# A change to a kernel

A Trainium2 kernel in raw Bass. Each change is traced through the code before it is run; then its result is given, and at the end why.

## The inputs

From the reference program:

~~~python
kernel_name = 'mk_hybrid_d1_jaxref_r8_0aa94e'
~~~

The reference program's inputs, by name, type and shape:

~~~text
L0_attn_a_x: float32 [4, 512, 256]
L0_attn_a_wq_down: float32 [192, 256]
L0_attn_a_wq_up: float32 [2048, 192]
L0_attn_a_wq_rope: float32 [1024, 192]
L0_attn_a_q_norm_w: float32 [192]
L0_attn_a_wkv_down: float32 [64, 256]
L0_attn_a_kv_norm_w: float32 [64]
L0_attn_a_wkv_up: float32 [4096, 64]
L0_attn_a_wk_rope: float32 [64, 256]
L0_attn_a_wo: float32 [256, 2048]
L0_attn_b_W_in: float32 [256, 256]
L0_attn_b_W_out: float32 [256, 256]
L0_attn_b_log_A: float32 [32, 8]
L0_attn_b_W_dt: float32 [32, 256]
L0_attn_b_b_dt: float32 [32]
L0_ffn_lut: float32 [16]
L0_ffn_gate_idx: int32 [688, 256]
L0_ffn_up_idx: int32 [688, 256]
L0_ffn_down_idx: int32 [256, 688]
~~~

## The kernel

This version passes the check below. Parts that the changes do not touch are left out, as marked.

~~~python
import concourse.bass as bass
from concourse import mybir
from contextlib import ExitStack
F32 = mybir.dt.float32
F32R = mybir.dt.float32r
BF16 = mybir.dt.bfloat16
I32 = mybir.dt.int32
ALU = mybir.AluOpType
ACT = mybir.ActivationFunctionType
P = 128
BATCH, SEQ, DIM = 4, 512, 256
TB = SEQ // P
CK = DIM // P
HEADS, NOPE, ROPE, DV = 16, 128, 64, 128
QR, KR = 192, 64
QB = QR - P
DOWN = QR + KR + ROPE
G = 4
UNITS = TB * (HEADS // G)
BLOCKS = (HEADS // G) * TB * (TB + 1) // 2
INTER = 688
FT = INTER // P
TAIL = INTER - FT * P
UP0 = 64
GT = 2 * FT + 1
GW = 2 * FT * P + UP0 + TAIL
LUT = 16
SM_SCALE = float(NOPE + ROPE) ** -0.5
LN_EPS, RMS_EPS = 1e-5, 1e-6
BIG = 1e30
# ... lines 31 to 36 stand in the diff
    return n // (HEADS // G)
def blocks_before(n):
    if n < 0:
        return blocks_before(UNITS + n) - blocks_before(UNITS)
    return sum(tile_of(m) + 1 for m in range(n))
def on_dve(n, h):
    return tile_of(n % UNITS) == TB - 1 and h == G - 1
def by_dve(n, k=0):
    whole, rest = divmod(n, UNITS)
    in_batch = [on_dve(m, h) for m in range(UNITS) for h in range(G)]
    return whole * sum(in_batch) + sum(in_batch[:G * rest + k])
def by_act(n, k=0):
    return G * n + k - by_dve(n, k)
def step_of(b, nb, step, n, *k):
    if 0 <= n < UNITS:
        step(b, n, *k)
    elif n >= UNITS and nb is not None:
        step(nb, n - UNITS, *k)
def ahead(s, b, nb):
    u, m = (s, b + 1) if s < UNITS + 4 else (s - UNITS, BATCH + 1 if nb is None else nb + 1)
    return (u, m) if m <= BATCH else (-1, None)
def token_count(b, k):
    return 1 + 14 * b + k - 4 * (b - (k == 0)) if b else 1 + k
def free_after(e, sem, count):
    if not (isinstance(count, int) and count <= 0):
        e.wait_ge(sem, count)
class Arena:
    def __init__(self, nc, start, size):
        self.nc, self.at, self.end = nc, start, start + size
    def __call__(self, name, shape, dt):
        n = 2 if dt == BF16 else 4
        for s in shape[1:]:
            n *= s
        t = self.nc.alloc_sbuf_tensor_at(name, shape, dt, offset=self.at)
        self.at += (n + 31) // 32 * 32
        assert self.at <= self.end, (name, self.at, self.end)
        return t
def build(nc, x_in, wq_down, wq_up, wq_rope, q_norm_w, wkv_down, kv_norm_w, wkv_up, wk_rope, wo,
          w_in, w_out, log_a, w_dt, b_dt, lut_in, gate_idx, up_idx, down_idx,
          c_ident, c_mask, c_cos, c_sin, out):
    ctx = ExitStack()
    with ctx:
# ... lines 79 to 82 left out
        w_gu = keep("w_gu", [P, GT, DIM], F32)
        w_dn = keep("w_dn", [P, CK * INTER], F32)
        raw_gu = nc.alloc_sbuf_tensor_at("raw_gu", [P, GT, DIM], I32, offset=keep.at - 4 * (GT * DIM + CK * INTER))
        raw_dn = nc.alloc_sbuf_tensor_at("raw_dn", [P, CK, INTER], I32, offset=keep.at - 4 * CK * INTER)
# ... lines 87 to 91 left out
        cos2 = keep("cos2", [P, TB, ROPE], F32)
        sin2 = keep("sin2", [P, TB, ROPE], F32)
        mask = keep("mask", [P, TB * P], F32)
        ident = keep("ident", [P, P], F32)
        lut = keep("lut", [P, LUT], F32)
        qn_a = keep("qn_a", [P, 1], F32)
        qn_b = keep("qn_b", [P, 1], F32)
        kvn = keep("kvn", [P, KR], F32)
# ... lines 100 to 111 left out
        AT_COLS = BATCH * TB
# ... lines 113 to 128 left out
        wa_hi = r1("wa_hi", [P, HEADS, 2, KR], F32R)
        wa_lo = r1("wa_lo", [P, HEADS, 2, KR], F32R)
        wb_hi = r1("wb_hi", [P, HEADS, 2, KR], F32R)
        wb_lo = r1("wb_lo", [P, HEADS, 2, KR], F32R)
# ... lines 133 to 149 left out
        k_rot = r2("k_rot", [P, TB, ROPE], F32)
# ... lines 151 to 155 left out
        v_hl = r2("v_hl", [P, 2, TB, 2, KR], F32R)
        prep_at = r2.at
        q_tok = r2("q_tok", [P, 2, G, P], F32)
        q_rot = r2("q_rot", [P, G, ROPE], F32)
# ... lines 160 to 162 left out
        late_at = r2.at
        pt_hi = r2("pt_hi", [P, 2, G, P], F32R)
        pt_lo = r2("pt_lo", [P, 2, G, P], F32R)
        o_a = r2("o_a", [P, 2, G, P], F32R)
        o_b = r2("o_b", [P, 2, G, P], F32R)
        r2f = Arena(nc, r2_at, r2_size)
        st_hi = r2f("st_hi", [P, CK, SEQ], F32R)
        st_lo = r2f("st_lo", [P, CK, SEQ], F32R)
        silu = r2f("silu", [P, 2, SEQ], F32)
        h_f = r2f("h_f", [P, 2, SEQ], F32)
        xp = r2f("xp", [P, CK, SEQ], F32)
        sp = r2f("sp", [P, CK, SEQ], F32)
        dts = r2f("dts", [P, CK, SEQ], F32)
        decay = r2f("decay", [P, CK, SEQ], F32)
        ys = r2f("ys", [P, CK, SEQ], F32)
        y_hi = r2f("y_hi", [P, CK, SEQ], F32R)
        y_lo = r2f("y_lo", [P, CK, SEQ], F32R)
        wdt_t = r2f("wdt_t", [P, CK, DIM], F32)
        ssm_nat = nc.alloc_sbuf_tensor_at("ssm_nat", [P, 3, CK, DIM], F32, offset=r2_at)
        r2p = Arena(nc, prep_at, late_at - prep_at)
        dn_nat = r2p("dn_nat", [P, 5, DIM], F32)
        wqr = r2p("wqr", [P, HEADS // 2, QR + QB], F32)
        wkn = r2p("wkn", [P, HEADS, KR], F32)
        wv2 = nc.alloc_sbuf_tensor_at("wv2", [P, HEADS, 2, KR], F32, offset=late_at - 4 * G * SEQ)
        wo_t = nc.alloc_sbuf_tensor_at("wo_t", [P, HEADS, DIM], F32, offset=late_at)
        GC = GT * DIM // 8
        hot = nc.alloc_sbuf_tensor_at("hot", [P, GC], F32, offset=lut_at)
        total = nc.alloc_sbuf_tensor_at("total", [P, GC], F32, offset=lut_at + 4 * GC)
        GU_CHUNKS, DN_CHUNKS = GT * DIM // GC, -(-CK * INTER // GC)
        bank = [nc.alloc_psum_tensor(f"bank{i}", [P, 512], F32) for i in range(8)]
        def sem(name):
            return ctx.enter_context(nc.semaphore(name))
        x_in_s = [sem(f"x_in{b}") for b in range(BATCH)]
        const_in, bias_in, ident_in, tables_in = sem("const_in"), sem("bias_in"), sem("ident_in"), sem("tables_in")
        dnat_in, ssm_in, wkn_in, wv_in, wqr_in, wo_in = (
            sem(n) for n in ("dnat_in", "ssm_in", "wkn_in", "wv_in", "wqr_in", "wo_in"))
        wqu_in = [sem(f"wqu_in{k}") for k in range(2)]
        gu_in, dn_in = sem("gu_in"), sem("dn_in")
        consts = sem("consts")
        pads = sem("pads")
        a_exp, a_ready = sem("a_exp"), sem("a_ready")
# ... lines 204 to 209 stand in the diff
        at_bn, at_agg, at_ref = sem("at_bn"), sem("at_agg"), sem("at_ref")
        at_root = sem("at_root")
        wo_b_in = sem("wo_b_in")
        xt_mm, xt_hi_s, xt_lo_s = sem("xt_mm"), sem("xt_hi_s"), sem("xt_lo_s")
        dp_mm, dp_cp, sq, rms_ref, tok = (
# ... lines 215 to 221 stand in the diff
        pt_mm, pt_hi_s, pt_lo_s, pv_mm = sem("pt_mm"), sem("pt_hi_s"), sem("pt_lo_s"), sem("pv_mm")
        o_hi_s, o_lo_s, y_mm = sem("o_hi_s"), sem("o_lo_s"), sem("y_mm")
        o_dup = [sem(f"o_dup{k}") for k in range(2)]
        x_add, f_add, s_add = sem("x_add"), sem("f_add"), sem("s_add")
        gu_mm, silu_s, hf_s, hhi_s, hlo_s, dn_mm = (
            sem(n) for n in ("gu_mm", "silu_s", "hf_s", "hhi_s", "hlo_s", "dn_mm"))
        xp_mm, xp_cp, dt_mm, so_mm = sem("xp_mm"), sem("xp_cp"), sem("dt_mm"), sem("so_mm")
        sp_act, sp_relu, dt_sum, dec_s, scan_s = (
            sem(n) for n in ("sp_act", "sp_relu", "dt_sum", "dec_s", "scan_s"))
        y_hi_s, y_lo_s = sem("y_hi_s"), sem("y_lo_s")
        stored = sem("stored")
        block = ctx.enter_context(nc.Block())
        def t_down(c):
            def pe(e, o):
                for r, rows in ((0, P), (1, P), (2, ROPE)):
                    last = nc.tensor.transpose(o[:, r * P:r * P + rows], dn_nat[0:rows, r, c * P:(c + 1) * P],
                                               ident[0:rows, 0:rows])
                return last
            def act(e, o):
                return nc.scalar.copy(down_hi[:, c, :], o[:, 0:DOWN])
            def dve(e, o):
                return nc.vector.tensor_tensor(down_lo[:, c, :], o[:, 0:DOWN], down_hi[:, c, :], ALU.subtract)
            return pe, act, dve
        def split_scaled(o, hi, lo, s):
            def act(e, b):
                return nc.scalar.activation(hi, o(b), ACT.Copy, scale=s[:, 0:1])
            def dve(e, b):
                return nc.vector.scalar_tensor_tensor(out=lo, in0=o(b), scalar=s[:, 0:1],
                                                      in1=hi, op0=ALU.mult, op1=ALU.subtract)
            return act, dve
        def t_nope(part, k):
            hs = slice(8 * k, 8 * k + 8)
            hi, lo, s = ((wa_hi, wa_lo, qn_a), (wb_hi, wb_lo, qn_b))[part]
            def pe(e, o):
                for j in range(8):
                    last = nc.tensor.matmul(o[:, j * KR:(j + 1) * KR], wqu[:, 8 * k + j, part * P:(part + 1) * P],
                                            wkn[:, 8 * k + j, :], start=True, stop=True)
                return last
            return (pe, *split_scaled(lambda b: b[:, :].rearrange("p (h r) -> p h r", h=8),
                                      hi[:, hs, 0, :], lo[:, hs, 0, :], s))
        def t_rope(part, k):
# ... lines 263 to 312 left out
        def t_dt_in():
# ... lines 314 to 319 left out
            _, act, dve = t_ssm(1)
            return pe, act, dve
        def t_vo(k):
# ... lines 323 to 330 left out
            def dve(e, o):
                return nc.vector.tensor_tensor(wo_b[0:KR, 2 * k:2 * k + 2, :],
                                               o[0:KR, :].rearrange("p (h n) -> p h n", h=2),
                                               wo_a[0:KR, 2 * k:2 * k + 2, :], ALU.subtract)
            return pe, act, dve
        def t_gu(c, k):
            lo_t, hi_t = 4 * k, min(4 * k + 4, GT)
            c0, c1 = lo_t * P, min(hi_t * P, GW)
            def pe(e, o):
                for t in range(lo_t, hi_t):
                    n = min(P, GW - t * P)
                    last = nc.tensor.transpose(o[:, (t - lo_t) * P:(t - lo_t) * P + n], w_gu[0:n, t, c * P:(c + 1) * P],
# ... lines 343 to 349 left out
        def t_dn(k):
            tail = k == FT // 2
            def pe(e, o):
                for j in range(2):
                    f = 2 * k + j
                    n = min(P, INTER - f * P)
                    for r in range(CK):
                        last = nc.tensor.transpose(o[0:n, j * DIM + r * P:j * DIM + (r + 1) * P],
                                                   w_dn[:, r * INTER + f * P:r * INTER + f * P + n], ident[:, :])
# ... lines 359 to 381 left out
        gu_sums = (LUT - 1) * GU_CHUNKS
        dn_sums = (LUT - 1) * DN_CHUNKS
        G_TASKS = [(lut_sum, gu_sums, t_gu(c, k), 2 + 2 * k + c) for k in range(3) for c in range(CK)]
        L_TASKS = [(lut_sum, gu_sums + dn_sums, t_dn(k), 4 + k) for k in range(3)]
# ... lines 386 to 397 left out
        def pe_tasks(e, k0, k1):
            for k in range(k0, k1):
                load, count, (pe, _, _), at = TASKS[k]
# ... lines 401 to 409 left out
                free_after(e, prep_dve, bank_free(k))
                pe(e, bank[at]).then_inc(prep_mm, 1)
        def act_tasks(e, k0, k1):
            for k in range(k0, k1):
                _, _, (_, act, _), at = TASKS[k]
# ... lines 415 to 421 left out
        def dve_tasks(e, k0, k1):
            for k in range(k0, k1):
                _, _, (_, _, dve), at = TASKS[k]
# ... lines 425 to 437 left out
        def rsqrt_step(k, sem_, c0, v, r, t):
# ... lines 439 to 442 left out
            elif k == 1:
                last = e.tensor_scalar(r.bitcast(I32), t.bitcast(I32), -1.0, float(0x5F3759DF), ALU.mult, ALU.add)
            elif k % 3 == 2:
                last = e.tensor_tensor(t, r, r, ALU.mult)
            elif k % 3 == 0:
                last = e.scalar_tensor_tensor(out=t, in0=t, scalar=-0.5, in1=v, op0=ALU.mult, op1=ALU.mult)
            else:
                last = e.scalar_tensor_tensor(out=r, in0=t, scalar=1.5, in1=r, op0=ALU.add, op1=ALU.mult)
            last.then_inc(sem_, 1)
        LN_STEPS = TB + 1 + RSQRT + TB
        def first_stats():
# ... lines 454 to 461 left out
            e.tensor_scalar(at_v[:, tiles], at_mv[:, tiles, 1], LN_EPS, None, ALU.add).then_inc(at_ref, 1)
# ... lines 463 to 472 left out
        def rest_aggregate(k0, k1):
            e = nc.vector
            e.wait_ge(at_bn, TB + k1)
            settle(2 * G)
            for k in range(k0, k1):
                e.bn_aggr(at_mv[:, TB + k, :], at_stats[:, TB + k, :]).then_inc(at_agg, 1)
        def rest_variance():
            e, tiles = nc.vector, slice(TB, BATCH * TB)
            e.wait_ge(at_agg, BATCH * TB)
            e.tensor_scalar(at_v[:, tiles], at_mv[:, tiles, 1], LN_EPS, None, ALU.add).then_inc(rms_ref, 1)
        def at_norm(p, t, e=nc.vector):
            free_after(e, xt_mm, 2 * p)
# ... lines 485 to 491 left out
            e.tensor_scalar(xn[:, t, :], rows(x).rearrange("p a d -> p (a d)"), rows(at_mv)[:, :, 0], rows(at_r),
                            ALU.subtract, ALU.mult).then_inc(ln_norm, 1)
        def ln_step(k, p, xb):
# ... lines 495 to 501 left out
            elif k == TB:
# ... lines 503 to 508 left out
                e.tensor_scalar(ln_v[:, :], mv[:, :, 1], LN_EPS, None, ALU.add).then_inc(ln_ref, 1)
            elif k <= TB + RSQRT:
                rsqrt_step(k - TB - 1, ln_ref, c0, ln_v[:, :], ln_r[:, :], ln_t[:, :])
            elif k < LN_STEPS:
# ... lines 513 to 515 left out
                e.tensor_scalar(xn[:, t, :], rows(t), mv[:, t, 0:1], ln_r[:, t:t + 1],
                                ALU.subtract, ALU.mult).then_inc(ln_norm, 1)
# ... lines 518 to 553 left out
        def dve_x_add(b, t, o):
            xr = x[:, bass.ds(b * TB + t, 1), :].rearrange("p a d -> p (a d)")
            nc.vector.tensor_tensor(xr, o[:, 0:DIM], xr, ALU.add).then_inc(x_add, 1)
# ... lines 557 to 575 left out
        primed = {
            "act": [qa_cp, s_exp],
# ... lines 578 to 584 left out
        def _(sp_):
# ... lines 586 to 591 left out
            sp_.dma_start(dn_nat[QB:QB + KR, 1, :], wkv_down[:, :]).then_inc(dnat_in, 16)
# ... lines 593 to 600 left out
            qrr = wq_rope.rearrange("(g hh r two) q -> hh two r g q", hh=2, two=2, r=ROPE // 2)
# ... lines 602 to 613 left out
            for k in range(2):
                hs = slice(HEADS // 2 * k, HEADS // 2 * (k + 1))
                sp_.wait_ge(prep_act, V0 + 4 * k + 4)
                sp_.dma_start(wo_b[KR:P, hs, :].bitcast(F32), wo_a[KR:P, hs, :].bitcast(F32)).then_inc(wo_b_in, 16)
# ... lines 618 to 623 left out
                for c in range(CK):
                    sp_.dma_start(ssm_nat[:, 1, c, :],
                                  w_dt[c * hpc:(c + 1) * hpc, :].unsqueeze(1).to_broadcast([hpc, DIM // 32, DIM]))\
                        .then_inc(ssm_in, 16)
            def duplicate(b, n):
                sp_.wait_ge(o_hi_s, b * UNITS + n + 1)
                sp_.dma_start(o_b[0:KR, n % 2, :, :].bitcast(F32), o_a[0:KR, n % 2, :, :].bitcast(F32)).then_inc(o_dup[n % 2], 16)
            for b in range(BATCH):
                for n in range(UNITS):
                    duplicate(b, n)
                    if b == BATCH - 1 and n == 0:
                        load_ssm()
            for b in range(BATCH):
                for t in range(TB):
                    sp_.wait_ge(f_add, BATCH * TB + b * TB + t + 1)
                    sp_.dma_start(outr[b, :, t, :], x[:, b * TB + t, :]).then_inc(stored, 16)
            sp_.wait_ge(stored, 16 * BATCH * TB)
        @block.gpsimd
        def _(pool):
            nc.gpsimd.memset(raw_gu[:, GT - 1, :].bitcast(F32), 0.0).then_inc(pads, 1)
            pool.wait_ge(pads, 1)
            pool.wait_ge(wqu_in[0], 16)
            nc.gpsimd.tensor_copy(wqu[:, 0:8, QR:QR + QB], wqu[:, 0:8, P:QR]).then_inc(qu_dup, 1)
            pool.wait_ge(wqr_in, 64)
            nc.gpsimd.tensor_copy(wqr[:, :, QR:QR + QB], wqr[:, :, P:QR]).then_inc(qr_dup, 1)
            pool.wait_ge(wqu_in[1], 16)
            nc.gpsimd.tensor_copy(wqu[:, 8:16, QR:QR + QB], wqu[:, 8:16, P:QR]).then_inc(qu_dup, 1)
            for t in range(TB):
                at_norm(1, t, nc.gpsimd)
            pool.wait_ge(wv_in, 16)
            nc.gpsimd.tensor_copy(wv2[:, :, 1, :], wv2[:, :, 0, :]).then_inc(v_dup, 1)
            pool.wait_ge(wo_in, 16)
            for k, src in enumerate((gate_idx, up_idx)):
                pool.dma_start(raw_gu[:, k:2 * FT:2, :],
                               src[0:FT * P, :].rearrange("(t p) d -> p t d", p=P)).then_inc(gu_in, 16)
                pool.dma_start(raw_gu[k * UP0:k * UP0 + TAIL, GT - 1, :], src[FT * P:INTER, :]).then_inc(gu_in, 16)
            pool.dma_start(raw_dn[:, :, :], down_idx.rearrange("(c p) f -> p c f", p=P)).then_inc(dn_in, 16)
            hpc = P // (DIM // 32)
            for c in range(CK):
                pool.dma_start(dt_bias[:, c:c + 1],
                               b_dt[c * hpc:(c + 1) * hpc].unsqueeze(1).unsqueeze(2).to_broadcast([hpc, DIM // 32, 1]))\
                    .then_inc(bias_in, 16)
# ... lines 666 to 687 stand in the diff
            act.dma_start(qn_a[:, :], q_norm_w[0:P].unsqueeze(1)).then_inc(const_in, 16)
            for k in range(2):
                act.dma_start(qn_b[k * QB:(k + 1) * QB, :], q_norm_w[P:QR].unsqueeze(1)).then_inc(const_in, 16)
            act.dma_start(kvn[:, :], kv_norm_w.unsqueeze(0).to_broadcast([P, KR])).then_inc(const_in, 16)
            act.dma_start(lut[:, :], lut_in.unsqueeze(0).to_broadcast([P, LUT])).then_inc(const_in, 16)
            for c in range(CK):
                act.dma_start(a_neg[:, c:c + 1], log_a.rearrange("h (e a) -> (h e) a", a=1)[c * P:(c + 1) * P, :])\
                    .then_inc(const_in, 16)
            act.wait_ge(consts, 1)
            nc.scalar.activation(warm[:, 0:1], one[:, :], ACT.Sqrt)
            act.wait_ge(at_ref, 1)
            nc.scalar.activation(at_t[:, 0:TB], at_v[:, 0:TB], ACT.Sqrt).then_inc(at_root, 1)
            nc.scalar.activation(warm[:, 2 * BATCH + 2:2 * BATCH + 3], one[:, :], ACT.Exp)
            def down_copy(b, t):
                act.wait_ge(dp_mm, b * TB + t + 1)
                if t == 0:
                    act.wait_ge(at_mm, 1 + 3 * b)
                    act.wait_ge(tok, token_count(b, 0))
                nc.scalar.copy(cd[:, t, :], down_bank(b, t)[:, 0:DOWN]).then_inc(dp_cp, 1)
            def mean_squares(b, t):
                if b:
                    act.wait_ge(dp_cp, b * TB + t + 1)
                else:
                    act.wait_ge(dp_mm, t + 1)
                tile = cd[:, t, :] if b else down_bank(0, t)
                for k, (c0, c1) in enumerate(((0, QR), (QR, QR + KR))):
                    if t + k:
                        act.wait_ge(sq, (b * TB + t) * 2 + k)
                    nc.scalar.activation(squares[:, 0:c1 - c0], tile[:, c0:c1], ACT.Square,
                                         scale=float(c1 - c0) ** -0.5, accum_out=ms[:, 2 * t + k:2 * t + k + 1])\
                        .then_inc(sq, 1)
            def query_scale(b, k):
                act.wait_ge(rms_ref, (RSQRT + 1) * (b + 1) + 1)
                for t in (2 * k, 2 * k + 1):
                    nc.scalar.activation(cd[:, t, 0:QR], cd[:, t, 0:QR], ACT.Copy, scale=rms_r[:, 2 * t:2 * t + 1])\
                        .then_inc(tok_q, 1)
            def feature_high(b, k):
                dst, src, _, _ = feature_major(b, k)
                act.wait_ge(at_mm, 1 + 3 * b + k + 1)
                nc.scalar.copy(dst, src).then_inc(at_hi, 1)
            def exp(b, n, h):
                w = (tile_of(n) + 1) * P
                act.wait_ge(s_max, b * HEADS * TB + G * n + h + 1)
                if h == 0:
                    free_after(act, pt_mm, b * BLOCKS + blocks_before(n - 1))
# ... lines 733 to 735 left out
            def q_copy(b, n):
                act.wait_ge(qa_mm, b * UNITS + n + 1)
                free_after(act, qt_mm, b * UNITS + n - 1)
                nc.scalar.copy(q_tok[:, n % 2, :, 0:KR], heads(bank[0])[:, :, 0:KR]).then_inc(qa_cp, 1)
            def qt_high(b, n):
                act.wait_ge(qt_mm, b * UNITS + n + 1)
                free_after(act, s_mm, b * HEADS * TB + G * (n - 1))
# ... lines 743 to 751 left out
            def pt_high(b, n, j):
# ... lines 753 to 756 left out
                free_after(act, pv_mm, b * BLOCKS + c - 1)
                nc.scalar.copy(pt_hi[:, c % 2, :, :].rearrange("p h d -> p (h d)"), bank[4 + c % 2][:, :])\
                    .then_inc(pt_hi_s, 1)
            def out_high(b, n):
                act.wait_ge(pv_mm, b * BLOCKS + blocks_before(n + 1))
                free_after(act, y_mm, b * UNITS + n - 1)
                nc.scalar.copy(o_a[:, n % 2, :, :].rearrange("p h d -> p (h d)"), bank[6][:, :])\
                    .then_inc(o_hi_s, 1)
            def act_slot(s, b, nb):
                def do(step, n, *k):
                    step_of(b, nb, step, n, *k)
# ... lines 768 to 830 left out
            def gate(k, m):
                act.wait_ge(gu_mm, GU * k + 2 * m + 1)
                free_after(act, hf_s, (FT + 1) * k + m - 1)
# ... lines 834 to 845 left out
            def dt_abs(b, m):
                act.wait_ge(dt_mm, CK * b + m + 1)
                free_after(act, dt_sum, CK * b)
                nc.scalar.activation(sp[:, m, :], bank[6 + m][:, :], ACT.Abs, bias=dt_bias[:, m:m + 1])\
                    .then_inc(sp_act, 1)
            def dt_relu(b, m):
                free_after(act, dec_s, CK * b)
                nc.scalar.activation(dts[:, m, :], bank[6 + m][:, :], ACT.Relu, bias=dt_bias[:, m:m + 1])\
                    .then_inc(sp_relu, 1)
            def xp_copy(b):
                free_after(act, scan_s, CK * b)
# ... lines 857 to 859 left out
            def y_high(b, m):
                act.wait_ge(scan_s, CK * b + m + 1)
                free_after(act, so_mm, CK * b)
# ... lines 863 to 869 left out
            def decays(b):
                free_after(act, scan_s, CK * b)
# ... lines 872 to 948 left out
        def _(dve):
# ... lines 950 to 957 left out
            half = ROPE // 2
            TOKEN_STEPS = 1 + RSQRT + 2 * TB + 4
            def token_step(k, b):
                kr = cd[:, :, QR + KR:DOWN]
                c0 = (RSQRT + 1) * b + 2
                n = k - 1 - RSQRT
                if k == 0:
                    dve.wait_ge(sq, (b + 1) * 2 * TB)
                    nc.vector.tensor_scalar(rms_v[:, :], ms[:, :], RMS_EPS, None, ALU.add).then_inc(rms_ref, 1)
                elif n < 0:
                    cols = slice(AT_COLS if b else TB, AT_COLS + 2 * TB)
                    rsqrt_step(k - 1, rms_ref, c0, both_v[:, cols], both_r[:, cols], both_t[:, cols])
                elif n < TB:
                    dve.wait_ge(rms_ref, c0 + RSQRT)
                    nc.vector.tensor_scalar(cd[:, n, 0:QR], cd[:, n, 0:QR], rms_r[:, 2 * n:2 * n + 1], None, ALU.mult)\
                        .then_inc(tok, 1)
                elif n < 2 * TB:
                    t = n - TB
                    dve.wait_ge(rms_ref, c0 + RSQRT)
                    nc.vector.scalar_tensor_tensor(out=cd[:, t, QR:QR + KR], in0=cd[:, t, QR:QR + KR],
                                                   scalar=rms_r[:, 2 * t + 1:2 * t + 2], in1=kvn[:, :],
                                                   op0=ALU.mult, op1=ALU.mult).then_inc(tok, 1)
                elif n < 2 * TB + 2:
                    a = slice(0, half) if n == 2 * TB else slice(half, ROPE)
                    o = slice(half, ROPE) if n == 2 * TB else slice(0, half)
                    nc.vector.tensor_tensor(k_rot[:, :, a], kr[:, :, o], sin2[:, :, a], ALU.mult).then_inc(tok, 1)
                elif n == 2 * TB + 2:
                    dve.wait_ge(tok, token_count(b, 10))
                    nc.vector.tensor_tensor(kr, kr, cos2[:, :, :], ALU.mult).then_inc(tok, 1)
                elif n == 2 * TB + 3:
                    dve.wait_ge(tok, token_count(b, 11))
                    nc.vector.tensor_tensor(kr, kr, k_rot[:, :, :], ALU.add).then_inc(tok, 1)
            def split_values(b):
                kv = cd[:, :, QR:QR + KR]
                nc.vector.tensor_copy(v_hl[:, b % 2, :, 0, :], kv).then_inc(tok, 1)
                dve.wait_ge(tok, token_count(b, 13))
                nc.vector.tensor_tensor(v_hl[:, b % 2, :, 1, :], kv, v_hl[:, b % 2, :, 0, :], ALU.subtract).then_inc(tok, 1)
            def feature_low(b, k):
                dst_hi, src, dst, hi = feature_major(b, k)
                dve.wait_ge(at_hi, 3 * b + k + 1)
                nc.vector.tensor_tensor(dst, src, hi, ALU.subtract).then_inc(at_lo, 1)
            def row_max(b, n, h):
                w = (tile_of(n) + 1) * P
                dve.wait_ge(s_mm, b * HEADS * TB + G * n + h + 1)
                free_after(dve, s_exp, 1 + b * HEADS * TB + G * (n - 2) + h + 1)
                settle(n % 2 * G + h)
                nc.vector.tensor_tensor_reduce(out=bank[2 + h % 2][:, 0:w], in0=bank[2 + h % 2][:, 0:w],
                                               in1=mask[:, TB * P - w:TB * P], scale=1.0, scalar=3e38,
                                               op0=ALU.add, op1=ALU.min,
                                               accum_out=bias_m[:, n % 2, h:h + 1]).then_inc(s_max, 1)
            def rope_q(b, n):
                i = tile_of(n)
                q, raw = q_tok[:, n % 2, :, KR:P], heads(bank[0])[:, :, KR:P]
# ... lines 1011 to 1025 stand in the diff
                nc.vector.tensor_tensor(qt_lo[:, n % 2, :, :].rearrange("p h d -> p (h d)"), bank[1][:, :],
                                        qt_hi[:, n % 2, :, :].rearrange("p h d -> p (h d)"), ALU.subtract)\
                    .then_inc(qt_lo_s, 1)
            def recip(b, n, k):
                dve.wait_ge(s_exp, 1 + b * HEADS * TB + G * n + 2 * k + 2)
                free_after(dve, norm_a, b * by_act(UNITS) + by_act(n - 2, 2 * k + 2))
                if on_dve(n - 2, 2 * k + 1):
                    free_after(dve, norm_d, b * by_dve(UNITS) + by_dve(n - 2, 2 * k + 2))
                nc.vector.reciprocal(rden[:, n % 2, 2 * k:2 * k + 2], den[:, n % 2, 2 * k:2 * k + 2])\
                    .then_inc(recip_s, 1)
            def normalise(b, n, h):
                if not on_dve(n, h):
                    return
                w = (tile_of(n) + 1) * P
                dve.wait_ge(recip_s, 2 * (b * UNITS + n) + h // 2 + 1)
                nc.vector.tensor_scalar(prob[:, n % 2, h, 0:w], prob[:, n % 2, h, 0:w],
                                        rden[:, n % 2, h:h + 1], None, ALU.mult).then_inc(norm_d, 1)
            def pt_low(b, n, j):
                if j > tile_of(n):
                    return
                c = blocks_before(n) + j
                dve.wait_ge(pt_hi_s, b * BLOCKS + c + 1)
                free_after(dve, pv_mm, b * BLOCKS + c - 1)
                nc.vector.tensor_tensor(pt_lo[:, c % 2, :, :].rearrange("p h d -> p (h d)"), bank[4 + c % 2][:, :],
                                        pt_hi[:, c % 2, :, :].rearrange("p h d -> p (h d)"), ALU.subtract)\
                    .then_inc(pt_lo_s, 1)
            def out_low(b, n):
                dve.wait_ge(o_hi_s, b * UNITS + n + 1)
                nc.vector.tensor_tensor(o_b[KR:P, n % 2, :, :].rearrange("p h d -> p (h d)"), bank[6][0:KR, :],
                                        o_a[0:KR, n % 2, :, :].rearrange("p h d -> p (h d)"), ALU.subtract)\
                    .then_inc(o_lo_s, 1)
            def add_output(b, n):
                if n % (HEADS // G) == HEADS // G - 1:
                    dve.wait_ge(y_mm, b * UNITS + n + 1)
                    dve_x_add(b, tile_of(n), bank[7])
            def front(s):
                if s == 0:
                    for k in range(TOKEN_STEPS - 2, TOKEN_STEPS):
                        token_step(k, 0)
                    dve_tasks(dve, N1, N1 + 1)
                    dve_tasks(dve, *early_tasks(0))
                if s == 1:
# ... lines 1068 to 1071 left out
                    nc.vector.tensor_scalar(a_neg[:, :], a_neg[:, :], -1.0, None, ALU.mult).then_inc(a_ready, 1)
# ... lines 1073 to 1077 left out
            def dve_slot(s, b, nb):
                def do(step, n, *k):
                    step_of(b, nb, step, n, *k)
# ... lines 1081 to 1177 left out
            def hidden(k, m):
# ... lines 1179 to 1181 left out
                free_after(dve, hlo_s, (FT + 1) * k + m - 1)
                if m < FT:
                    nc.vector.tensor_tensor(h_f[:, m % 2, :], bank[2 + m % 2][:, :], silu[:, m % 2, :],
                                            ALU.mult).then_inc(hf_s, 1)
                else:
                    nc.vector.tensor_tensor(h_f[0:TAIL, m % 2, :], bank[m % 2][UP0:UP0 + TAIL, :],
                                            silu[UP0:UP0 + TAIL, m % 2, :], ALU.mult).then_inc(hf_s, 1)
# ... lines 1189 to 1196 left out
            def ffn_norm(k, k0, k1):
                n = k + 1
                if n < STEPS:
                    if k0 == 0 and n >= BATCH:
                        dve.wait_ge(s_add, CK * (n - BATCH + 1))
                    for j in range(k0, k1):
                        ln_step(j, ffn_xt(n), n % BATCH)
            def ssm_norm(b, k0, k1):
                for j in range(k0, k1):
# ... lines 1206 to 1208 left out
            def softplus_sum(b):
                dve.wait_ge(sp_act, 4 * b + 4)
                dve.wait_ge(sp_relu, CK * b + 2)
                for m in range(CK):
                    nc.vector.tensor_tensor(dts[:, m, :], dts[:, m, :], sp[:, m, :], ALU.add).then_inc(dt_sum, 1)
            def scan(b, m):
                dve.wait_ge(dec_s, CK * b + m + 1)
                dve.wait_ge(xp_cp, CK * b + m + 1)
                free_after(dve, y_hi_s, CK * b)
                free_after(dve, y_lo_s, CK * b)
                nc.vector.tensor_tensor_scan(ys[:, m, :], decay[:, m, :], xp[:, m, :], 0.0,
                                             ALU.mult, ALU.add).then_inc(scan_s, 1)
            def y_low(b):
                free_after(dve, so_mm, CK * b)
# ... lines 1223 to 1226 left out
            def ssm_add(b):
                dve.wait_ge(f_add, TB * (b + 1))
                for j in range(CK):
                    dve.wait_ge(so_mm, CK * b + j + 1)
                    xr = x[:, b * TB + 2 * j:b * TB + 2 * j + 2, :].rearrange("p a d -> p (a d)")
                    nc.vector.tensor_tensor(xr, bank[3 - j][:, :], xr, ALU.add).then_inc(s_add, 1)
            def ffn_add(k, t):
# ... lines 1234 to 1237 left out
                nc.vector.tensor_tensor(xr, out_bank(t)[:, 0:DIM], xr, ALU.add).then_inc(f_add, 1)
# ... lines 1239 to 1303 left out
                hidden(0, 2)
                low(0, 2)
                dve_tasks(dve, L0, L0 + 2)
                hidden(0, 3)
                low(0, 3)
                dve_tasks(dve, L0 + 2, S0 + 1)
                hidden(0, 4)
                low(0, 4)
                hidden(0, 5)
                dve_xt(ffn_xt(1))
                low(0, 5)
                dve_tasks(dve, S0 + 1, S1 - 1)
                nxt = ssm_in_of(1)
                for t in range(TB):
                    ffn_add(0, t)
                    ssm_norm(nxt, t, t + 1)
                    if t == 1:
                        dve_tasks(dve, S1 - 1, S1)
            dve.wait_ge(x_add, 1 + BATCH * TB)
            dve_first()
            for k in range(1, STEPS):
                dve_step(k)
        @block.tensor
        def _(pe):
            prime(pe, "pe")
            pe.wait_ge(ident_in, 16)
            pe_xt(0)
            pe_tasks(pe, D0, N0)
            def down(b, t):
                tt = slice(t * P, (t + 1) * P)
                split_mm(down_bank(b, t)[:, 0:DOWN],
                         [(xt_hi[:, c, tt], xt_lo[:, c, tt], down_hi[:, c, :], down_lo[:, c, :])
                          for c in range(CK)], True, True).then_inc(dp_mm, 1)
            def to_features(b, k):
                _, o, _, _ = feature_major(b, k)
                c0, c1 = ((0, P), (P, QR), (QR, DOWN))[k]
                for t in range(TB):
                    last = nc.tensor.transpose(o[:, t * P:(t + 1) * P], cd[:, t, c0:c1], ident[:, :])
                last.then_inc(at_mm, 1)
            def q_up(b, n):
                tt = slice(tile_of(n) * P, (tile_of(n) + 1) * P)
                g = n % (HEADS // G)
# ... lines 1346 to 1352 stand in the diff
                o = bank[0][:, :]
                nc.tensor.matmul(o, qa_hi[:, b % 2, tt], w(wa_hi), start=True, stop=False)
                nc.tensor.matmul(o, qa_hi[:, b % 2, tt], w(wa_lo), start=False, stop=False)
                nc.tensor.matmul(o, qa_lo[:, b % 2, tt], w(wa_hi), start=False, stop=False)
# ... lines 1357 to 1363 stand in the diff
                    last = nc.tensor.transpose(bank[1][:, h * P:(h + 1) * P], q_tok[:, n % 2, h, :], ident[:, :])
                last.then_inc(qt_mm, 1)
            def scores(b, n, h):
                w = (tile_of(n) + 1) * P
                if h == 0:
                    pe.wait_ge(qt_hi_s, b * UNITS + n + 1)
                    pe.wait_ge(qt_lo_s, 1 + b * UNITS + n + 1)
                if h == 0 and n == 0:
                    pe.wait_ge(at_hi, 3 * b + 3)
                    pe.wait_ge(at_lo, 3 * b + 3)
                free_after(pe, s_exp, 1 + b * HEADS * TB + G * n + h - 1)
                split_mm(bank[2 + h % 2][:, 0:w],
                         [(qt_hi[:, n % 2, h, :], qt_lo[:, n % 2, h, :], kt_hi[:, b % 2, 0:w], kt_lo[:, b % 2, 0:w])],
                         True, True).then_inc(s_mm, 1)
            def p_transpose(b, n, j):
                if j > tile_of(n):
                    return
                c = blocks_before(n) + j
                if j == 0:
                    pe.wait_ge(norm_a, b * by_act(UNITS) + by_act(n + 1))
                    if on_dve(n, G - 1):
                        pe.wait_ge(norm_d, b * by_dve(UNITS) + by_dve(n + 1))
                free_after(pe, pt_lo_s, b * BLOCKS + c - 1)
                for h in range(G):
                    last = nc.tensor.transpose(bank[4 + c % 2][:, h * P:(h + 1) * P],
                                               prob[:, n % 2, h, j * P:(j + 1) * P], ident[:, :])
                last.then_inc(pt_mm, 1)
            def values(b, n, j):
                if j > tile_of(n):
                    return
                c = blocks_before(n) + j
                if j == 0:
                    pe.wait_ge(o_lo_s, 1 + b * UNITS + n)
                if j == 0 and n == 0:
                    pe.wait_ge(tok, token_count(b, 14))
                v = v_hl[:, b % 2, j, :, :].rearrange("p a r -> p (a r)")
                pe.wait_ge(pt_hi_s, b * BLOCKS + c + 1)
                nc.tensor.matmul(bank[6][:, :], v, pt_hi[:, c % 2, :, :].rearrange("p h d -> p (h d)"),
                                 start=j == 0, stop=False)
                pe.wait_ge(pt_lo_s, b * BLOCKS + c + 1)
                nc.tensor.matmul(bank[6][:, :], v, pt_lo[:, c % 2, :, :].rearrange("p h d -> p (h d)"),
                                 start=False, stop=j == tile_of(n)).then_inc(pv_mm, 1)
# ... lines 1406 to 1418 left out
            def pe_slot(s, b, nb):
                def do(step, n, *k):
                    step_of(b, nb, step, n, *k)
# ... lines 1422 to 1514 left out
            def up(o, c0, cols):
                pairs = [(gu_hi[:, c, c0:c0 + cols], gu_lo[:, c, c0:c0 + cols], xt_hi[:, c, :], xt_lo[:, c, :])
                         for c in range(CK)]
                split_mm(o[0:cols, :], pairs, True, True).then_inc(gu_mm, 1)
            def gate_up(k, m):
                free_after(pe, hf_s, (FT + 1) * k + m - 1)
                if m < 2:
                    free_after(pe, f_add, TB * (k - 1) + m + 1)
# ... lines 1523 to 1529 left out
            def projections(b):
                wait_xt(pe, ssm_xt(b))
                for j, at, done in ((1, 6, dt_mm), (0, 4, xp_mm)):
                    for m in range(CK):
                        mm = slice(m * P, (m + 1) * P)
                        split_mm(bank[at + m][:, :],
                                 [(ssm_hi[:, j, c, mm], ssm_lo[:, j, c, mm], st_hi[:, c, :], st_lo[:, c, :])
                                  for c in range(CK)], True, True).then_inc(done, 1)
# ... lines 1538 to 1550 left out
            def ffn_down(k, si, inside=None):
                for pair in range(0, TB, 2):
# ... lines 1553 to 1557 left out
                    for t in (pair, pair + 1):
                        if pair == 0:
                            pe.wait_ge(hf_s, (FT + 1) * k + FT + t)
                        else:
                            free_after(pe, f_add, TB * (k - 1) + t + 1)
# ... lines 1563 to 1628 left out
def _constants(np):
# ... lines 1630 to 1632 left out
    inv = (1.0 / np.float32(10000.0) ** (np.arange(0, ROPE, 2, dtype=np.float32) / np.float32(ROPE))).astype(np.float32)
    ang = np.outer(np.arange(SEQ, dtype=np.float32), inv).astype(np.float32)
    c, s = np.cos(ang), np.sin(ang)
    cos2 = np.concatenate([c, c], 1).reshape(TB, P, ROPE).transpose(1, 0, 2)
    sin2 = np.concatenate([-s, s], 1).reshape(TB, P, ROPE).transpose(1, 0, 2)
    return {"ident": ident, "mask": mask, "cos2": np.ascontiguousarray(cos2), "sin2": np.ascontiguousarray(sin2)}
def kernel(**inputs):
# ... lines 1640 to 1646 left out
    for name, value in named:
        a = _np.ascontiguousarray(value)
        arrays[f"in_{name}_dram"] = a
        args.append(nc.dram_tensor(f"in_{name}_dram", a.shape, _mybir.dt.from_np(a.dtype), kind="ExternalInput").ap())
# ... lines 1651 to 1654 left out
~~~

## The check

Each version is built for the chip and then run in the instruction-level simulator with its race detector on. The run must end, and the outputs must be finite and agree with the reference within bounds. A version can fail by a data race, a semaphore race, a deadlock, NaN or inf, wrong values, a read of memory that it has not written, or a refusal by the build. The simulator fills memory that was never written with NaN and refuses most reads of bytes that still belong to an earlier tile.

## Change 1, to the kernel above

~~~diff
--- before.py
+++ after.py
@@ -31,6 +31,8 @@
 DEPTH = 6
 GAPS = 13
 LEAD = 8
+ADD_FROM = 4
+BETWEEN = (7, 7, 7, 6, 5, 5, 5, 5, 5, 5, 6, 6, 7, 7, 7, 7)
 TOKEN_AT = (0, 2, 3, 8, 10)
 NORM_AT = (1, 9)
 def tile_of(n):
@@ -204,6 +206,7 @@
         qn_ready = sem("qn_ready")
         qu_dup, qr_dup, v_dup = sem("qu_dup"), sem("qr_dup"), sem("v_dup")
         lut_hot, lut_sum = sem("lut_hot"), sem("lut_sum")
+        lut_idx = sem("lut_idx")
         prep_mm, prep_act, prep_dve = sem("prep_mm"), sem("prep_act"), sem("prep_dve")
         ln_stats, ln_aggr, ln_ref, ln_norm = (
             sem(n) for n in ("ln_stats", "ln_aggr", "ln_ref", "ln_norm"))
@@ -215,7 +218,7 @@
             sem(n) for n in ("dp_mm", "dp_cp", "sq", "rms_ref", "tok"))
         tok_q = sem("tok_q")
         at_mm, at_hi, at_lo = sem("at_mm"), sem("at_hi"), sem("at_lo")
-        qa_mm, qa_cp, q_rope = sem("qa_mm"), sem("qa_cp"), sem("q_rope")
+        qa_mm, qa_cp, q_mul, q_rope = sem("qa_mm"), sem("qa_cp"), sem("q_mul"), sem("q_rope")
         qt_mm, qt_hi_s, qt_lo_s = sem("qt_mm"), sem("qt_hi_s"), sem("qt_lo_s")
         s_mm, s_max, s_exp = sem("s_mm"), sem("s_max"), sem("s_exp")
         recip_s, norm_a, norm_d = sem("recip_s"), sem("norm_a"), sem("norm_d")
@@ -666,22 +669,51 @@
             pool.wait_ge(const_in, 16 * 7)
             pool.wait_ge(gu_in, 64)
             pool.wait_ge(dn_in, 16)
-            n_hot = n_sum = 0
-            for raw, w_flat in ((raw_gu[:, :, :].rearrange("p t d -> p (t d)"), w_gu[:, :, :].rearrange("p t d -> p (t d)")),
-                                (raw_dn[:, :, :].rearrange("p c f -> p (c f)"), w_dn[:, :])):
-                cols = raw.shape[1]
-                for c in range(0, cols, GC):
-                    n = min(GC, cols - c)
-                    for v in range(LUT):
-                        nc.gpsimd.tensor_scalar((hot if v else total)[:, 0:n], raw[:, c:c + n], float(v),
-                                                lut[:, v:v + 1], ALU.is_equal, ALU.mult).then_inc(lut_hot, 1)
-                        n_hot += 1
-                        pool.wait_ge(lut_hot, n_hot)
-                        if v:
-                            dst = total[:, 0:n] if v < LUT - 1 else w_flat[:, c:c + n]
-                            nc.gpsimd.tensor_tensor(dst, total[:, 0:n], hot[:, 0:n], ALU.add).then_inc(lut_sum, 1)
-                            n_sum += 1
-                            pool.wait_ge(lut_sum, n_sum)
+            flat = [(raw[:, c:c + n], w[:, c:c + n]) for raw, w in (
+                (raw_gu[:, :, :].rearrange("p t d -> p (t d)"), w_gu[:, :, :].rearrange("p t d -> p (t d)")),
+                (raw_dn[:, :, :].rearrange("p c f -> p (c f)"), w_dn[:, :]))
+                for c in range(0, raw.shape[1], GC) for n in (min(GC, raw.shape[1] - c),)]
+            def lookup(k):
+                raw, w = flat[k // (2 * LUT)]
+                n, chunk, step = w.shape[1], k // (2 * LUT), k % (2 * LUT)
+                v = step // 2
+                if step == 0:
+                    nc.gpsimd.tensor_copy(w, raw).then_inc(lut_idx, 1)
+                    pool.wait_ge(lut_idx, chunk + 1)
+                elif step % 2:
+                    nc.gpsimd.tensor_scalar((hot if v else total)[:, 0:n], w, float(v), lut[:, v:v + 1],
+                                            ALU.is_equal, ALU.mult).then_inc(lut_hot, 1)
+                    pool.wait_ge(lut_hot, chunk * LUT + v + 1)
+                else:
+                    dst = total[:, 0:n] if v < LUT else w
+                    nc.gpsimd.tensor_tensor(dst, total[:, 0:n], hot[:, 0:n], ALU.add).then_inc(lut_sum, 1)
+                    pool.wait_ge(lut_sum, chunk * (LUT - 1) + v - 1)
+            def last_sum(chunk):
+                _, w = flat[chunk]
+                n = w.shape[1]
+                nc.gpsimd.tensor_tensor(w, total[:, 0:n], hot[:, 0:n], ALU.add).then_inc(lut_sum, 1)
+                pool.wait_ge(lut_sum, (chunk + 1) * (LUT - 1))
+            def lookups(k0, k1):
+                for k in range(k0, min(k1, LOOKUPS)):
+                    if k % (2 * LUT) == 2:
+                        continue
+                    lookup(k)
+                    if k % (2 * LUT) == 2 * LUT - 1:
+                        last_sum(k // (2 * LUT))
+            def rope_add(b, n):
+                q = q_tok[:, n % 2, :, KR:P]
+                pool.wait_ge(q_mul, 3 * (b * UNITS + n + 1))
+                nc.gpsimd.tensor_tensor(q, q, q_rot[:, :, :], ALU.add).then_inc(q_rope, 1)
+            LOOKUPS = 2 * LUT * len(flat)
+            done = 0
+            for b in range(BATCH):
+                for n in range(UNITS):
+                    if b or n >= ADD_FROM:
+                        rope_add(b, n)
+                        step = BETWEEN[n]
+                        lookups(done, done + step)
+                        done += step
+            lookups(done, LOOKUPS)
         @block.scalar
         def _(act):
             prime(act, "act")
@@ -1011,15 +1043,16 @@
                 cs = cos2[:, i:i + 1, :].to_broadcast([P, G, ROPE])
                 s0 = sin2[:, i:i + 1, 0:half].to_broadcast([P, G, half])
                 s1 = sin2[:, i:i + 1, half:ROPE].to_broadcast([P, G, half])
-                k = b * 4 * UNITS + 4 * n
+                k = b * UNITS + n
                 dve.wait_ge(qa_cp, 1 + b * UNITS + n + 1)
                 free_after(dve, qt_mm, b * UNITS + n - 1)
-                nc.vector.tensor_tensor(q, raw, cs, ALU.mult).then_inc(q_rope, 1)
+                nc.vector.tensor_tensor(q, raw, cs, ALU.mult).then_inc(q_mul, 1)
                 free_after(dve, q_rope, k)
-                nc.vector.tensor_tensor(q_rot[:, :, 0:half], raw[:, :, half:ROPE], s0, ALU.mult).then_inc(q_rope, 1)
-                nc.vector.tensor_tensor(q_rot[:, :, half:ROPE], raw[:, :, 0:half], s1, ALU.mult).then_inc(q_rope, 1)
-                dve.wait_ge(q_rope, k + 3)
-                nc.vector.tensor_tensor(q, q, q_rot[:, :, :], ALU.add).then_inc(q_rope, 1)
+                nc.vector.tensor_tensor(q_rot[:, :, 0:half], raw[:, :, half:ROPE], s0, ALU.mult).then_inc(q_mul, 1)
+                nc.vector.tensor_tensor(q_rot[:, :, half:ROPE], raw[:, :, 0:half], s1, ALU.mult).then_inc(q_mul, 1)
+                if b == 0 and n < ADD_FROM:
+                    dve.wait_ge(q_mul, 3 * k + 3)
+                    nc.vector.tensor_tensor(q, q, q_rot[:, :, :], ALU.add).then_inc(q_rope, 1)
             def qt_low(b, n):
                 dve.wait_ge(qt_hi_s, b * UNITS + n + 1)
                 free_after(dve, s_mm, b * HEADS * TB + G * (n - 1))
@@ -1346,7 +1379,7 @@
                 def w(m):
                     return m[:, g * G:(g + 1) * G, :, :].rearrange("p h a r -> p (h a r)")
                 pe.wait_ge(qa_cp, 1 + b * UNITS + n)
-                free_after(pe, q_rope, 4 * (b * UNITS + n) - 1)
+                free_after(pe, q_mul, 3 * (b * UNITS + n))
                 if n == 0:
                     pe.wait_ge(at_hi, 3 * b + 2)
                     pe.wait_ge(at_lo, 3 * b + 2)
@@ -1357,7 +1390,7 @@
                 nc.tensor.matmul(o, qb_hl[:, b % 2, tt], w(wb_hi), start=False, stop=False)
                 nc.tensor.matmul(o, qb_hl[:, b % 2, tt], w(wb_lo), start=False, stop=True).then_inc(qa_mm, 1)
             def q_transpose(b, n):
-                pe.wait_ge(q_rope, 4 * (b * UNITS + n + 1))
+                pe.wait_ge(q_rope, b * UNITS + n + 1)
                 pe.wait_ge(qa_cp, 1 + b * UNITS + n + 1)
                 pe.wait_ge(qt_lo_s, 1 + b * UNITS + n)
                 for h in range(G):
~~~

### Trace

1. The diff, hunk by hunk.
   - Constants: `ADD_FROM = 4` and a 16-entry `BETWEEN`.
   - New semaphores: `lut_idx` and `q_mul`.
   - Pool: the lookup loop is cut into steps. It uses `raw_gu`, `raw_dn`, `w_gu`, `w_dn`, `hot`, `total`, `lut_hot`, `lut_sum` and `lut_idx`. `rope_add` (on `q_tok` and `q_rot`) runs between the steps.
   - DVE `rope_q`: three multiplies count on `q_mul`. The add stays on DVE only for b = 0, n < 4. `q_rope` now counts one per unit.
   - PE: `q_up` waits `q_mul >= 3*(b*UNITS+n)`, and `q_transpose` waits `q_rope >= b*UNITS+n+1`.

2. Sizes. UNITS is 4*4 = 16. GT = 11, so GT*DIM = 2816, GC = 352 and there are 8 gu chunks. CK*INTER = 1376 gives 4 chunks, the last of 320 columns. `flat` has 12 entries and LOOKUPS = 32*12 = 384.

3. Does the step numbering keep the lookup complete? Chunk 0 by hand:
   - Step 0 copies the index; `lut_idx` reaches 1, as waited.
   - Step 1 (v = 0) writes `total`; `lut_hot` reaches 1.
   - Step 2 is skipped, since no second term exists yet.
   - Step 3 (v = 1) writes `hot`; `lut_hot` reaches 2.
   - Step 4 (v = 2) adds the v = 1 term, waiting `lut_sum` 0*15+2-1 = 1, which is what it makes.
   - Step 30 (v = 15) adds term 14; `lut_sum` reaches 14.
   - Step 31 makes term 15; `lut_hot` reaches 16.
   - `last_sum` writes `w`; `lut_sum` reaches 15.

   Chunk 5: step 1 waits `lut_hot` 81, `last_sum` waits 90. Chunk 11 ends at `lut_hot` 192 and `lut_sum` 180. The branch `dst = ... else w` in `lookup` is never taken, as v is at most 15. All sixteen terms are added once.

4. Does the in-place copy spoil the indices? `raw_gu` starts at `keep.at - 4*(GT*DIM + CK*INTER)`. `w_gu` takes 11264 bytes and `w_dn` 5504, both multiples of 32, so raw and w coincide byte for byte. `tensor_copy(w, raw)` turns each int32 into fp32 in its own four bytes, and each chunk is copied exactly once. The comparison then reads `w` as fp32 after the `lut_idx` wait. Indices under 16 are exact in fp32. The last-tile padding was set to zero by the `memset`, whose bits read as integer 0. The DMAs are covered by `gu_in` 64 (four DMAs) and `dn_in` 16.

5. Are Pool neighbours ordered? The Trainium skill's GPSIMD page warns that Q7 cores are not a barrier to one another; here every lookup operation is elementwise in its own partition and is followed by a wait on its own semaphore. `hot` is rewritten only after the sum that read it is counted. `total` is rewritten at the next chunk only after the `last_sum` wait. `rope_add` has no wait after it, but the following lookups touch none of `q_tok` or `q_rot`.

6. The rope add's inputs. For b = 0, n = 4 Pool waits `q_mul` 3*5 = 15. DVE alone increments `q_mul`, three per unit in queue order, so 15 needs all three products of unit 4. For the last unit 63 the wait is 192. Both operands are fp32 in SBUF with shape [P, G, ROPE], so Pool's lack of a PSUM path is not touched.

7. Can DVE overwrite `q_rot` while Pool reads it? Before the second multiply stands `free_after(dve, q_rope, k)` with k = b*16+n. At unit 5 it waits for 5, the add of unit 4 included; at unit 16 it waits for 16. That closes the single buffer. The first multiply writes only `q_tok[:, n % 2]`, guarded by `qt_mm >= b*16+n-1`. That transpose of unit n-2 itself waited for its add.

8. Two engines raise `q_rope`: can the increments mix? DVE raises it for units 0 to 3. At n = 4 DVE waits `q_rope >= 4` before its second multiply, so its fourth increment has happened before `q_mul` can reach 15 and release Pool. Afterwards only Pool increments. PE's wait of 4 at unit 3 therefore cannot be met by a Pool increment.

9. Bank 0. `q_up` of unit n waits `q_mul` 3*(b*16+n), meaning all three reads of the previous unit, the same set of reads the old 4*(...)-1 named. The first unit skips the wait because the count is 0. ScalarE's reader is covered by `qa_cp`. Pool reads no PSUM, so the add can safely trail this wait.

10. Can PE read an unfinished query? `q_transpose` waits `q_rope >= b*16+n+1`, `qa_cp` and `qt_lo_s`. For unit 4 the first is 5, which Pool supplies after its write. The multiplies precede the add through `q_mul`.

11. Deadlock through the lookups? `BETWEEN` sums to 97, and batch 0 from n = 4 uses 70. The running totals at batch ends are 70, 167, 264 and 361, leaving 23 for the tail. The gate/up sums (120) need 256 steps, reached after unit 14 of batch 2 (257). `L_TASKS` need 180, met only after the last rope add. `G_TASKS` use banks 2 to 7 and `L_TASKS` 4 to 6, which attention occupies with scores, transposes, values and output; this points to use after attention, and `dve_tasks(dve, L0, L0 + 2)` sits in the feed-forward part. The exact place of the G tasks on PE is left out. Lookups wait on nothing but Pool itself, so Pool always reaches the next `rope_add`.

12. Pool's entry to its first add. Its waits beforehand are on weight, constant and index loads plus `xt_mm`. `const_in` 112 matches the seven printed ACT DMAs. `wo_t` lies at `late_at`, over `pt_hi`, so it belongs to preparation. None depends on unit 4 in the printed lines.

13. `hot` and `total` now live until the end of attention. What `lut_at` overlays is left out. Totals of `lut_hot` and `lut_sum` are unchanged, so a wait for the full count still covers every use.

14. Weighing. The riskiest new access is Pool's read of the single `q_rot` against DVE's next write, closed by `free_after(dve, q_rope, k)`. The shared `q_rope` is ordered by that same wait. What remains is a hidden wait on `lut_sum` or old-scale `q_rope` inside omitted attention lines. No printed line yields a failure, so a pass is expected.

Verdict before the run: it passes the check (chance of passing: 84 in 100).

### Result

The version passed the check.

## Why change 1 passed

A near version failed with a semaphore race:

~~~text
SemaphoreRace: DVE (I-4367) increments semaphore 155:q_rope from 20 to 21 and is not ordered after PE (I-8603)'s wait for it >= 20, which can be met by Pool (I-369) (incremented it to 20) and also by this update: on hardware the wait may pass after either.
~~~

From that version to this one:

~~~diff
--- before.py
+++ after.py
@@ -219,5 +219,5 @@
         tok_q = sem("tok_q")
         at_mm, at_hi, at_lo = sem("at_mm"), sem("at_hi"), sem("at_lo")
-        qa_mm, qa_cp, q_rope = sem("qa_mm"), sem("qa_cp"), sem("q_rope")
+        qa_mm, qa_cp, q_mul, q_rope = sem("qa_mm"), sem("qa_cp"), sem("q_mul"), sem("q_rope")
         qt_mm, qt_hi_s, qt_lo_s = sem("qt_mm"), sem("qt_hi_s"), sem("qt_lo_s")
         s_mm, s_max, s_exp = sem("s_mm"), sem("s_max"), sem("s_exp")
@@ -703,5 +703,5 @@
             def rope_add(b, n):
                 q = q_tok[:, n % 2, :, KR:P]
-                pool.wait_ge(q_rope, b * 4 * UNITS + 4 * n + 3)
+                pool.wait_ge(q_mul, 3 * (b * UNITS + n + 1))
                 nc.gpsimd.tensor_tensor(q, q, q_rot[:, :, :], ALU.add).then_inc(q_rope, 1)
             LOOKUPS = 2 * LUT * len(flat)
@@ -1044,13 +1044,13 @@
                 s0 = sin2[:, i:i + 1, 0:half].to_broadcast([P, G, half])
                 s1 = sin2[:, i:i + 1, half:ROPE].to_broadcast([P, G, half])
-                k = b * 4 * UNITS + 4 * n
+                k = b * UNITS + n
                 dve.wait_ge(qa_cp, 1 + b * UNITS + n + 1)
                 free_after(dve, qt_mm, b * UNITS + n - 1)
-                nc.vector.tensor_tensor(q, raw, cs, ALU.mult).then_inc(q_rope, 1)
+                nc.vector.tensor_tensor(q, raw, cs, ALU.mult).then_inc(q_mul, 1)
                 free_after(dve, q_rope, k)
-                nc.vector.tensor_tensor(q_rot[:, :, 0:half], raw[:, :, half:ROPE], s0, ALU.mult).then_inc(q_rope, 1)
-                nc.vector.tensor_tensor(q_rot[:, :, half:ROPE], raw[:, :, 0:half], s1, ALU.mult).then_inc(q_rope, 1)
+                nc.vector.tensor_tensor(q_rot[:, :, 0:half], raw[:, :, half:ROPE], s0, ALU.mult).then_inc(q_mul, 1)
+                nc.vector.tensor_tensor(q_rot[:, :, half:ROPE], raw[:, :, 0:half], s1, ALU.mult).then_inc(q_mul, 1)
                 if b == 0 and n < ADD_FROM:
-                    dve.wait_ge(q_rope, k + 3)
+                    dve.wait_ge(q_mul, 3 * k + 3)
                     nc.vector.tensor_tensor(q, q, q_rot[:, :, :], ALU.add).then_inc(q_rope, 1)
             def qt_low(b, n):
@@ -1380,5 +1380,5 @@
                     return m[:, g * G:(g + 1) * G, :, :].rearrange("p h a r -> p (h a r)")
                 pe.wait_ge(qa_cp, 1 + b * UNITS + n)
-                free_after(pe, q_rope, 4 * (b * UNITS + n) - 1)
+                free_after(pe, q_mul, 3 * (b * UNITS + n))
                 if n == 0:
                     pe.wait_ge(at_hi, 3 * b + 2)
@@ -1391,5 +1391,5 @@
                 nc.tensor.matmul(o, qb_hl[:, b % 2, tt], w(wb_lo), start=False, stop=True).then_inc(qa_mm, 1)
             def q_transpose(b, n):
-                pe.wait_ge(q_rope, 4 * (b * UNITS + n + 1))
+                pe.wait_ge(q_rope, b * UNITS + n + 1)
                 pe.wait_ge(qa_cp, 1 + b * UNITS + n + 1)
                 pe.wait_ge(qt_lo_s, 1 + b * UNITS + n)
~~~

The easiest place to break is the hand-over of the RoPE add from DVE to Pool, where two engines raise `q_rope`.

In the near version the multiplies also counted on `q_rope`, with `k = 4 * n` in batch 0. For unit 4, Pool waits for 19 and its add makes 20. PE's `q_transpose` waits for `4 * (4 + 1)` = 20. Unit 5's first DVE multiply stands before `free_after(dve, q_rope, k)`, and its `qt_mm` wait is only 4, so it does not cover unit 4's transpose. It can raise the counter too. That fits the message: DVE 20 to 21, PE's wait for 20, Pool's increment. The ids name no line, but the counts give units 4 and 5: of PE's printed waits on `q_rope`, only unit 4's `q_transpose` asks for 20, and DVE's first increment after unit 4's multiplies is unit 5's first. In the other order, DVE makes 20 and PE may transpose a query whose add is unfinished; that order was not run.

Here the multiplies count on `q_mul`, raised by DVE alone, and `q_rope` counts only finished adds. DVE makes 1 to 4. At unit 4, `free_after(dve, q_rope, k)` waits for 4 before the later multiplies, and Pool needs `q_mul` 15. Pool makes every later count.

The deciding rule fits the message: an increment ordered neither after a wait nor after the increments which that wait counted must not be able to meet it in place of another engine's increment.

The trace in hindsight. The forecast was right. Step 8 decided it, with steps 6 and 10: one maker for each `q_rope` count. Step 14 credits `free_after(dve, q_rope, k)`, but that line also stood in the near version; the move of the multiplies to `q_mul` is what closes the fault.

Step 12 is false in "Its waits beforehand are on weight, constant and index loads plus `xt_mm`": Pool also has `pool.wait_ge(pads, 1)`, which its own `memset` meets, and `at_norm` has left-out lines.

Steps 11 to 13 rested on left-out lines: where PE runs the G tasks, and what `lut_at` overlays. The pass settles both for the simulator run, along with the feared old-scale `q_rope` wait; it does not settle them for the chip.

To carry over. When part of a counted sequence moves to another engine, check each wait on the shared semaphore for an earlier-placed increment of the next round that could supply the awaited count; here a separate `q_mul` removed it.
